# A change to a kernel

A Trainium2 kernel in raw Bass. Each change is traced through the code before it is run; then its result is given, and at the end why.

## The inputs

From the reference program:

~~~python
kernel_name = 'mk_gnn_ffn_d1_gnn_r8_d09e81'
~~~

The reference program's inputs, by name, type and shape:

~~~text
x: float32 [384, 1024]
src: int32 [6144]
dst: int32 [6144]
edge_type_5: int32 [6144]
L0_gnn_edge_type_weights: float32 [4]
L0_gnn_wq: float32 [1024, 1024]
L0_gnn_bq: float32 [1024]
L0_gnn_wk: float32 [1024, 1024]
L0_gnn_bk: float32 [1024]
L0_gnn_wv: float32 [1024, 1024]
L0_gnn_bv: float32 [1024]
L0_gnn_wiq: float32 [1024, 1024]
L0_gnn_biq: float32 [1024]
L0_gnn_wik: float32 [1024, 1024]
L0_gnn_bik: float32 [1024]
L0_gnn_wiv: float32 [1024, 1024]
L0_gnn_biv: float32 [1024]
L0_gnn_wo: float32 [1024, 1024]
L0_gnn_bo: float32 [1024]
L0_ffn_ln_g: float32 [1024]
L0_ffn_ln_b: float32 [1024]
L0_ffn_router_w: float32 [1024, 8]
L0_ffn_eg: float32 [8, 1024]
L0_ffn_eb: float32 [8, 1024]
L0_ffn_W1: float32 [8, 1024, 512]
L0_ffn_b1: float32 [8, 512]
L0_ffn_W2: float32 [8, 1024, 512]
L0_ffn_b2: float32 [8, 512]
L0_ffn_Wo: float32 [8, 512, 1024]
L0_ffn_bo: float32 [8, 1024]
~~~

## The kernel

This version passes the check below. Parts that the changes do not touch are left out, as marked.

~~~python
from contextlib import ExitStack, contextmanager
import numpy as np
import concourse.bass as bass
from concourse import mybir
from concourse.alu_op_type import AluOpType as ALU
F32 = mybir.dt.float32
F32R = mybir.dt.float32r
F16 = mybir.dt.float16
I32 = mybir.dt.int32
U32 = mybir.dt.uint32
ACT = mybir.ActivationFunctionType
AX = mybir.AxisListType.X
P = 128
N = 384
NT = N // P
D = 1024
KT = D // P
# ... lines 18 to 22 left out
NE = 8
# ... lines 24 to 26 left out
NEG = -1e30
BIG = 3.0e38
# ... lines 29 to 31 left out
GNN_CHUNKS = 7 * 4
# ... lines 33 to 36 left out
def expert_order():
    order = []
# ... lines 39 to 53 left out
FIRST = GNN_CHUNKS + 5
# ... lines 55 to 61 left out
def gnn_ffn(nc, x, src, dst, ety, srcb, dstb, ew, wg, bcols, bo, lng, lnb, lnbc_in, rw, egc, ebc, wf, b1, b2, be, out):
    ctx = ExitStack()
    with ctx:
        def sem(name):
            return ctx.enter_context(nc.semaphore(name))
        def psum(name, shape, dt=F32):
            return ctx.enter_context(nc.psum_tensor(name, shape, dt))
        def sb(stack, name, shape, dt):
            return stack.enter_context(nc.sbuf_tensor(name, shape, dt))
# ... lines 71 to 77 left out
        with gnn:
# ... lines 79 to 86 left out
            k_lo = sb(gnn, "k_lo", [P, KT, N], F32R)
# ... lines 88 to 101 left out
            q_hi = sb(gnn, "q_hi", [P, KT, N], F32R)
            q_lo = sb(gnn, "q_lo", [P, KT, N], F32R)
            pr = sb(gnn, "pr", [P, 3, 2, NT, N], F32)
        with ExitStack() as ffn:
# ... lines 106 to 113 left out
            xg_hi = sb(ffn, "xg_hi", [P, 2, KT, P], F32R)
            xg_lo = sb(ffn, "xg_lo", [P, 2, KT, P], F32R)
# ... lines 116 to 130 left out
            xf, u = xfb[:, 0:NT, :], xfb[:, NT, :]
            brow = sb(ffn, "brow", [P, 2 * D], F32R)
            with ExitStack() as router:
                xft = sb(router, "xft", [P, KT, P], F32)
            raws += [raw5[:, :], xfb[:, NT - 1:NT + 1, :].rearrange("p a d -> p (a d)")]
# ... lines 136 to 141 stand in the diff
            egb = sb(ffn, "egb", [P, 2, NE, KT], F32)
            selx = sb(ffn, "selx", [P, 3, P], F32R)
            r8 = sb(ffn, "r8", [P, 12, NT, NE], F32)
            r3 = sb(ffn, "r3", [P, 10, NT], F32)
            sels = sb(ffn, "sels", [P, NE], F32)
            sel16 = sb(ffn, "sel16", [P, NT, NE], F16)
            ones16 = sb(ffn, "ones16", [P, P], F16)
            later16 = sb(ffn, "later16", [P, P], F16)
            slots16 = sb(ffn, "slots16", [P, P], F16)
            tok16 = sb(ffn, "tok16", [P, NT], F16)
            slot_tok = sb(ffn, "slot_tok", [P, NE], U32)
            most = sb(ffn, "most", [P, 1], I32)
            over_cols = sb(ffn, "over_cols", [P, 2, KT], F32)
            lnbc, bw = over_cols[:, 0, :], over_cols[:, 1, :]
# ... lines 156 to 163 left out
        ps = psum("ps", [P, 8, CW])
        B = [ps[:, i, :] for i in range(8)]
        raw_ready = [sem(f"raw_ready{s}") for s in range(RAWS)]
        hi_done, lo_done, chunk_used = sem("hi_done"), sem("lo_done"), sem("chunk_used")
        x_in = [sem(f"x_in{t}") for t in range(NT)]
        edges_in, bias_in, keys_in = sem("edges_in"), sem("bias_in"), [sem("keys_in0"), sem("keys_in1")]
        consts_ready = sem("consts_ready")
        stats_ready, rstd_ready, pool_chain = sem("stats_ready"), sem("rstd_ready"), sem("pool_chain")
        normed, x_turned, x_hi, x_lo = sem("normed"), sem("x_turned"), sem("x_hi"), sem("x_lo")
        dve_chain, act_chain = sem("dve_chain"), sem("act_chain")
        bank_hi, group_evacuated = sem("bank_hi"), sem("group_evacuated")
        types_ready, base_filled, base_ready, base_stored = sem("types_ready"), sem("base_filled"), sem("base_ready"), sem("base_stored")
        places_ready, scattered, mask_in = sem("places_ready"), sem("scattered"), sem("mask_in")
        score_ready, score_max, exp_done = sem("score_ready"), sem("score_max"), sem("exp_done")
        inverse_ready, inverse_last = sem("inverse_ready"), sem("inverse_last")
        normalised, normalised_last = sem("normalised"), sem("normalised_last")
        v_act, v_dve = sem("v_act"), sem("v_dve")
        p_turned, at_act, at_dve = sem("p_turned"), sem("at_act"), sem("at_dve")
        attended, o_hi_done, o_lo_done = sem("attended"), sem("o_hi_done"), sem("o_lo_done")
        proj_ready, resid_in = sem("proj_ready"), sem("resid_in")
        stored = sem("stored")
        ffn_in, rows_in, ffn_consts, rows_ready = sem("ffn_in"), sem("rows_in"), sem("ffn_consts"), sem("rows_ready")
        resid_ready, var_ready, fr_ready, z_ready = sem("resid_ready"), sem("var_ready"), sem("fr_ready"), sem("z_ready")
        xf_turned, xft_ready, logits_ready, z_stored = sem("xf_turned"), sem("xft_ready"), sem("logits_ready"), sem("z_stored")
# ... lines 188 to 193 stand in the diff
            sem("x2_clipped"), sem("silu_done"), sem("h_ready"), sem("h_turned"), sem("ht_hi_done"), sem("ht_lo_done"))
        y_ready, y_stored = sem("y_ready"), [sem("y_stored0"), sem("y_stored1")]
        y_rows_in = [[sem(f"y_rows_in{j}_{t}") for t in range(NT)] for j in range(2)]
        last_oh, last_oh_turned, last_oh_ready = sem("last_oh"), sem("last_oh_turned"), sem("last_oh_ready")
        slot_gates, y_half, y_hi_done, y_lo_done = sem("slot_gates"), sem("y_half"), sem("y_hi_done"), sem("y_lo_done")
        rows_scaled, tile_added, last_summed, out_ready = sem("rows_scaled"), sem("tile_added"), sem("last_summed"), sem("out_ready")
        most_ready, over_raw, over_cols_in = sem("most_ready"), [sem(f"over_raw{s}") for s in range(3)], sem("over_cols_in")
        over_w_hi, over_w_lo, over_expert, over_z_in = sem("over_w_hi"), sem("over_w_lo"), sem("over_expert"), sem("over_z_in")
        over_sel, over_turned, over_hi, over_lo = sem("over_sel"), sem("over_turned"), sem("over_hi"), sem("over_lo")
        over_up, over_clipped, over_silu, over_h = sem("over_up"), sem("over_clipped"), sem("over_silu"), sem("over_h")
        over_scaled, over_h_turned, over_h_hi, over_h_lo, over_down, over_added = (
            sem("over_scaled"), sem("over_h_turned"), sem("over_h_hi"), sem("over_h_lo"), sem("over_down"), sem("over_added"))
        over_dve = sem("over_dve")
# ... lines 207 to 222 left out
        last_slots = hi[SLOT[UP_LAST]][:, D:D + 2 * NT * P].rearrange("p (e t s) -> p e t s", e=2, t=NT)
        y_hi = [hi[SLOT[c]][:, 0:D] for c in (UP_LAST, UP_LAST + 1)]
        y_lo = [lo[SLOT[c]][:, 0:D] for c in (UP_LAST, UP_LAST + 1)]
        slot_gate = r3[:, 7, 0:2]
# ... lines 227 to 232 stand in the diff
            if group >= 10:
                return [B[1], B[7], B[3]] if group == 10 else B[4:7]
            return [B[3], B[7], B[0], B[1]] if group % 2 == 0 else [B[2], B[4], B[5], B[6]]
        def wait_evacuated(engine, m):
# ... lines 237 to 249 left out
        def crowded(engine, at_end=None):
# ... lines 251 to 259 left out
        def _(sp):
            xv = x.rearrange("(t p) d -> p t d", p=P)
            for t in range(NT):
                sp.dma_start(xin[:, t, :], xv[:, t, :]).then_inc(x_in[t], 16)
            def load(c):
                if raw_before(c) is not None:
                    wait_lo(sp, raw_before(c))
                srcw = wg[c] if c < GNN_CHUNKS else wf[EXPERT_ORDER[c - GNN_CHUNKS][0], EXPERT_ORDER[c - GNN_CHUNKS][1]]
                sp.dma_start(raws[RAW[c]], srcw).then_inc(raw_ready[RAW[c]], 16)
            for c in range(GNN_CHUNKS):
                load(c)
                if c == 3:
                    sp.wait_ge(base_ready, 1)
                    sp.dma_start(mask_rows, mask8[:, :, :]).then_inc(base_stored, 16)
            sp.wait_ge(score_ready, NT * HEADS)
            for t in range(NT):
                sp.dma_start(xres[:, t, :], xv[:, t, :]).then_inc(resid_in, 16)
            for a, b in ((bob, bo), (lngb, lng), (lnbb, lnb)):
                sp.dma_start(a, b.partition_broadcast(P)).then_inc(resid_in, 16)
            load(GNN_CHUNKS)
            load(GNN_CHUNKS + 1)
            sp.wait_ge(rows_in, 1)
            for a, b in ((rws[:, :, :], rw), (lnbc, lnbc_in), (egb[:, 0, :, :], egc), (egb[:, 1, :, :], ebc)):
                sp.dma_start(a, b).then_inc(ffn_in, 16)
            for r in (0, 32):
                for a, cut in ((b1, slice(0, CW)), (b2, slice(CW, 2 * CW)), (be, slice(D, 2 * D))):
                    sp.dma_start(brow_f[r:r + NE, cut], a).then_inc(ffn_in, 16)
            for c in (GNN_CHUNKS + 2, GNN_CHUNKS + 4, GNN_CHUNKS + 5):
                load(c)
            sp.wait_ge(rows_ready, 1)
            load(GNN_CHUNKS + 3)
            for t in range(NT):
                sp.wait_ge(z_ready, t + 1)
                sp.dma_start(zbuf[t * P:(t + 1) * P, :], xf[:, t, :]).then_inc(z_stored, 16)
                if t == 1:
# ... lines 295 to 301 stand in the diff
            stores = 0
            for c in range(XF_FREE, CHUNKS):
                if stores < LAST[0] and c == min(f0(stores + 2) + 8, CHUNKS - 1):
# ... lines 305 to 311 stand in the diff
                sp.wait_ge(over_sel, e + 1)
                for j in range(EXP_CHUNKS):
                    if j >= 3:
                        sp.wait_ge(over_w_lo, e * EXP_CHUNKS + (j - 2))
                    sp.dma_start(raws[j % 3], wf[bass.ds(e, 1), j].rearrange("o p c -> (o p) c")).then_inc(over_raw[j % 3], 16)
                for j, a in enumerate((egc, ebc)):
                    sp.dma_start(over_cols[:, j, :], a[:, bass.ds(e, 1), :].rearrange("p o k -> p (o k)")).then_inc(over_cols_in, 16)
                for t in range(1, NT):
                    if t > 1:
                        sp.wait_ge(over_turned, e * (NT - 1) + (t - 1))
                    sp.dma_start(xg[:, 1, :], zbuf[t * P:(t + 1) * P, :]).then_inc(over_z_in, 16)
            for n in range(2 * NT):
                rows, cut = slice(n % NT * P, (n % NT + 1) * P), slice(n // NT * CW, (n // NT + 1) * CW)
                sp.wait_ge(out_ready, n + 1)
                sp.dma_start(out[rows, cut], xres[:, n % NT, cut]).then_inc(stored, 16)
            sp.wait_ge(stored, 16 * 2 * NT)
        @block.gpsimd
        def _(pool):
            chain = [0]
            def link(ins):
                chain[0] += 1
                ins.then_inc(pool_chain, 1)
                pool.wait_ge(pool_chain, chain[0])
# ... lines 335 to 343 left out
            link(pool.memset(mask8[:, :, :], NEG))
            for t in range(NT):
                pool.wait_ge(stats_ready, t + 1)
                link(pool.tensor_scalar(rs[:, t:t + 1], mv[:, t, 1:2], EPS, None, ALU.add))
                ins = pool.tensor_tensor(rs[:, 3 + t:4 + t], rs[:, t:t + 1], halfneg, ALU.pow)
                if t < 2:
                    link(ins)
                    link(pool.tensor_tensor(nmr[:, t:t + 1], mv[:, t, 0:1], rs[:, 3 + t:4 + t], ALU.mult))
                    ins = pool.tensor_scalar(nmr[:, t:t + 1], nmr[:, t:t + 1], -1.0, None, ALU.mult)
# ... lines 353 to 369 left out
            pool.memset(ones16[:, :], 1.0).then_inc(ffn_consts, 1)
            link(pool.memset(later16[:, :], 1.0))
            pool.affine_select(out=later16[:, :], in_=later16[:, :], compare_op=ALU.is_gt, fill=0.0, base=0,
                               pattern=[[1, P]], channel_multiplier=-1).then_inc(ffn_consts, 1)
            pool.iota(slots16[:, :], pattern=[[1, P]], base=0, channel_multiplier=0,
                      allow_small_or_imprecise_dtypes=True).then_inc(ffn_consts, 1)
            pool.iota(tok16[:, :], pattern=[[P, NT]], base=0, channel_multiplier=1,
                      allow_small_or_imprecise_dtypes=True).then_inc(ffn_consts, 1)
            pool.iota(r8[:, 10, :, :], pattern=[[0, NT], [-1, NE]], base=NE, channel_multiplier=0,
                      allow_small_or_imprecise_dtypes=True).then_inc(ffn_consts, 1)
            pool.iota(r8[:, 11, :, :], pattern=[[0, NT], [CAP, NE]], base=0, channel_multiplier=0,
                      allow_small_or_imprecise_dtypes=True).then_inc(ffn_consts, 1)
            def add_bias(t):
                pool.tensor_tensor(xres[:, t, :], xres[:, t, :], bob, ALU.add).then_inc(resid_ready, 1)
            for p in range(PAIRS):
                for a in range(2):
                    for i in range(2):
                        if a == 0:
                            pool.wait_ge(inverse_ready, 2 * p + i + 1)
                        pool.tensor_scalar(pr[:, p % 3, a, i, :], pr[:, p % 3, a, i, :], rinv[:, p % 3, i, a:a + 1], None,
                                           ALU.mult).then_inc(normalised, 1)
# ... lines 391 to 397 left out
            for t in range(NT):
# ... lines 399 to 402 left out
                pool.tensor_tensor(fr[:, t, 5:6], fr[:, t, 3:4], fr[:, t, 6:7], ALU.mult).then_inc(fr_ready, 1)
# ... lines 404 to 406 left out
                                        in_offset=bass.IndirectOffsetOnAxis(ap=rows_u[:, j, t:t + 1], axis=0)).then_inc(y_rows_in[j][t], 16)
            def gather_tokens(e, par):
                pool.indirect_dma_start(out=xg[:, par, :], out_offset=None, in_=zbuf[:, :],
# ... lines 410 to 423 stand in the diff
                    pool.wait_ge(xg_lo_done, 2 * e + 2)
                    gather_tokens(e + 2, e % 2)
                if e == NE - 1:
# ... lines 427 to 431 left out
                if e == NE - 1:
# ... lines 433 to 435 left out
                    for n in (4, 5):
                        t, j = GATHERS[n]
                        pool.wait_ge(rows_scaled, n - 3)
                        ins = pool.tensor_tensor(xres[:, t, :], xres[:, t, :], yg[:, YG_SLOT[n], :], ALU.add)
# ... lines 440 to 442 left out
                if 1 <= e < NE - 2:
                    pool.wait_ge(chunk_used, f0(e) + 5)
                    select(e + 2, (e + 2) % 3)
        @block.scalar
        def _(act):
# ... lines 448 to 462 left out
            def link(ins):
                chain[0] += 1
                ins.then_inc(act_chain, 1)
                act.wait_ge(act_chain, chain[0])
            for t in range(2):
                act.wait_ge(rstd_ready, t + 1)
                act.activation(xin[:, t, :], xin[:, t, :], ACT.Identity, scale=rs[:, 3 + t:4 + t], bias=nmr[:, t:t + 1]).then_inc(normed, 1)
# ... lines 470 to 493 left out
            for i in range(12):
# ... lines 495 to 503 left out
                if i == 0:
                    act.wait_ge(bias_in, 32)
                    link(act.activation(ewb[:, 1, :], ewb[:, 0, :], ACT.Abs))
                    link(act.activation(ewb[:, 1, :], ewb[:, 1, :], ACT.Exp, scale=-1.0))
# ... lines 508 to 539 left out
            for t in range(NT):
                if t:
                    act.wait_ge(logits_ready, t)
                for a in range(2):
                    act.wait_ge(xf_turned, 2 * t + a + 1)
                    act.activation(xft[:, 4 * a:4 * a + 4, :].rearrange("p k n -> p (k n)"), B[6 + a], ACT.Copy).then_inc(xft_ready, 1)
                if t:
                    split_hi((30, 32)[t - 1])
                act.wait_ge(fr_ready, 2 * t + 2)
# ... lines 549 to 557 stand in the diff
                        act.wait_ge(dve_scaled, 1)
                        act.sem_inc(xg_scaled, 1)
                        act.activation(xg_hi[:, par, 4:8, :].rearrange("p k n -> p (k n)"), xg[:, par, CW:D], ACT.Copy).then_inc(xg_hi_done, 1)
                        continue
                    act.wait_ge(xg_turned, 2 * e + a + 1)
                    for k in range(4 * a, 4 * a + 4):
                        ins = act.activation(xg[:, par, k * P:(k + 1) * P], B[5 + a][:, (k % 4) * P:(k % 4 + 1) * P],
                                             ACT.Identity, scale=egb[:, 0, e, k:k + 1], bias=egb[:, 1, e, k:k + 1])
                    ins.then_inc(xg_scaled, 1)
                    act.wait_ge(xg_scaled, 2 * e + a + 1)
                    act.activation(xg_hi[:, par, 4 * a:4 * a + 4, :].rearrange("p k n -> p (k n)"), xg[:, par, a * CW:(a + 1) * CW],
                                   ACT.Copy).then_inc(xg_hi_done, 1)
            def silu(e):
                act.wait_ge(x2_clipped, e + 1)
                act.activation(sg[:, :], x2c[:, :], ACT.Silu).then_inc(silu_done, 1)
            def turned_hi(e, par):
# ... lines 574 to 579 stand in the diff
                    turned_hi(e - 1, (e - 1) % 2)
                for k in nxt[0:3]:
                    if k:
                        split_hi(k)
# ... lines 584 to 596 left out
            act.activation(y_hi[0], y[:, 0, :], ACT.Copy, scale=slot_gate[:, 0:1]).then_inc(y_hi_done, 1)
            act.wait_ge(most_ready, 1)
            for n in (4, 5):
                t, j = GATHERS[n]
                act.wait_ge(y_rows_in[j][t], 16)
                act.activation(yg[:, YG_SLOT[n], :], yg[:, YG_SLOT[n], :], ACT.Copy, scale=r3[:, 8 + j, t:t + 1]).then_inc(rows_scaled, 1)
            for half in range(2):
                act.wait_ge(y_half, half + 1)
                act.wait_ge(chunk_used, UP_LAST + 2)
                act.activation(y_hi[1][:, half * CW:(half + 1) * CW], y[:, 1, half * CW:(half + 1) * CW], ACT.Copy,
                               scale=slot_gate[:, 1:2]).then_inc(y_hi_done, 1)
            with crowded(act) as e:
# ... lines 609 to 613 left out
                for t in range(1, NT):
                    step = e * (NT - 1) + t
                    act.wait_ge(over_turned, step)
                    for k in range(KT):
                        ins = act.activation(xg[:, 0, k * P:(k + 1) * P], B[5 + k // 4][:, (k % 4) * P:(k % 4 + 1) * P],
                                             ACT.Identity, scale=over_cols[:, 0, k:k + 1], bias=over_cols[:, 1, k:k + 1])
# ... lines 620 to 627 left out
        def _(dve):
            chain = [0]
            def link(ins):
                chain[0] += 1
                ins.then_inc(dve_chain, 1)
                dve.wait_ge(dve_chain, chain[0])
            def split_lo(c):
                dve.wait_ge(hi_done, c + 1)
                dve.tensor_tensor(lo[SLOT[c]][:, :], raws[RAW[c]], f32(hi[SLOT[c]][:, :]), ALU.subtract).then_inc(lo_done, 1)
# ... lines 637 to 641 left out
            def x_norm(t):
                dve.wait_ge(rstd_ready, t + 1)
                dve.wait_ge(normed, t)
                dve.tensor_scalar(xin[:, t, :], xin[:, t, :], mv[:, t, 0:1], rs[:, 3 + t:4 + t], ALU.subtract, ALU.mult).then_inc(normed, 1)
# ... lines 646 to 698 left out
            def duplicates(q):
# ... lines 700 to 714 left out
                dve.tensor_tensor(bits[:, 1, part], colf[:, 2, part], colf[:, 3, part], ALU.add).then_inc(places_ready, 1)
            def maxima(p, i, heads=(0, 1)):
                if p >= 3 and i == 0:
                    dve.wait_ge(p_turned, 6 * (p - 2))
                for a in heads:
                    n = NT * p + i
                    dve.wait_ge(score_ready, 2 * n + a + 1)
                    dve.tensor_tensor_reduce(out=pr[:, p % 3, a, i, :], in0=SCORES[n % 2][a][:, 0:N], in1=mask8[:, i, :],
                                             scale=-SCALE8, scalar=BIG, op0=ALU.add, op1=ALU.min,
# ... lines 724 to 728 left out
            def normalise_last(p):
                dve.wait_ge(inverse_last, p + 1)
                for a in range(2):
                    dve.tensor_scalar(pr[:, p % 3, a, NT - 1, :], pr[:, p % 3, a, NT - 1, :], rinv[:, p % 3, NT - 1, a:a + 1], None,
                                      ALU.mult).then_inc(normalised_last, 1)
# ... lines 734 to 762 left out
            for p in range(PAIRS + 1):
                if p == 0:
                    inverse(1, 1)
                elif p + 1 < PAIRS:
# ... lines 767 to 781 left out
                if p >= 1:
                    dve.wait_ge(o_hi_done, p)
                    dve.scalar_tensor_tensor(out=t_lo[:, p - 1, :], in0=SUMMED[:, 0:N], scalar=gbias[:, 5, p - 1:p], in1=f32(t_hi[:, p - 1, :]),
                                             op0=ALU.add, op1=ALU.subtract).then_inc(o_lo_done, 1)
                if p == PAIRS - 1:
                    split_lo(OUT_LAST - 2)
            split_lo(OUT_LAST - 1)
            split_lo(OUT_LAST)
            split_lo(GNN_CHUNKS)
# ... lines 791 to 795 left out
            def centre(t, h):
                cut = slice(h * CW, (h + 1) * CW)
                dve.scalar_tensor_tensor(out=u[:, cut], in0=xres[:, t, cut], scalar=fmv[:, t, 0:1], in1=lngb[:, cut],
                                         op0=ALU.subtract, op1=ALU.mult).then_inc(u_ready, 1)
# ... lines 800 to 809 stand in the diff
                v, a, b = fmv[:, t, 1:2], fr[:, t, 2:3], fr[:, t, 0:1]
                link(dve.bn_aggr(fmv[:, t, 0:2], xstat[:, t, :, :].rearrange("p a b -> p (a b)")))
                if t:
                    dve.wait_ge(xf_turned, 2 * t)
                centre(t, 0)
# ... lines 815 to 825 stand in the diff
                                              op0=ALU.mult, op1=ALU.add))
                both_stats(xf[:, t, :], xstat[:, t, :, :], fmv[:, t, 2:4])
                link(dve.tensor_scalar(fr[:, t, 3:4], fmv[:, t, 2:3], -1.0, None, ALU.mult))
                dve.tensor_scalar(fr[:, t, 1:2], fmv[:, t, 3:4], EPS, None, ALU.add).then_inc(var_ready, 1)
                if t == 0:
                    dve.wait_ge(ffn_in, 16 * 10)
                    link(dve.tensor_copy(brow[:, :], brow_f[:, :]))
# ... lines 833 to 872 stand in the diff
                    link(dve.tensor_tensor(tmp[early], oh[early], pos[early], ALU.mult))
                    link(dve.tensor_reduce(r3[:, 5, :], tmp[early], AX, ALU.add))
                    link(dve.tensor_tensor(tmp[early], oh[early], first_row[early], ALU.mult))
                    link(dve.tensor_reduce(r3[:, 6, :], tmp[early], AX, ALU.add))
                    link(dve.scalar_tensor_tensor(out=r3[:, 3 + j, :], in0=r3[:, 5, :], scalar=float(CAP - 1),
                                                  in1=r3[:, 6, :], op0=ALU.min, op1=ALU.add))
                dve.tensor_copy(rows_u[:, :, :], r3[:, 3:5, :]).then_inc(rows_u_ready, 1)
            def gate_columns():
                dve.wait_ge(gates_ready, 1)
                link(dve.tensor_tensor(over_gate, oh1, wide(r3[:, 8, :]), ALU.mult))
                link(dve.tensor_tensor(tmp, oh2, wide(r3[:, 9, :]), ALU.mult))
                link(dve.tensor_tensor(tmp, tmp, over_gate, ALU.add))
                link(dve.scalar_tensor_tensor(out=over_gate, in0=pos, scalar=float(CAP), in1=tmp, op0=ALU.is_ge, op1=ALU.mult))
                link(dve.scalar_tensor_tensor(out=gates, in0=pos, scalar=float(CAP), in1=tmp, op0=ALU.is_lt, op1=ALU.mult))
                for j, oh in enumerate((oh1, oh2)):
                    link(dve.tensor_tensor(tmp[early], oh[early], gates[early], ALU.mult))
                    link(dve.tensor_reduce(r3[:, 8 + j, :], tmp[early], AX, ALU.add))
                dve.tensor_copy(most[:, :], r3[:, 2, 0:1]).then_inc(most_ready, 1)
            def tokens_lo(e, par):
                for a in range(2):
                    half = slice(4 * a, 4 * a + 4)
                    dve.wait_ge(xg_hi_done, 2 * e + a + 1)
                    dve.tensor_tensor(xg_lo[:, par, half, :].rearrange("p k n -> p (k n)"), xg[:, par, a * CW:(a + 1) * CW],
                                      f32(xg_hi[:, par, half, :]).rearrange("p k n -> p (k n)"), ALU.subtract).then_inc(xg_lo_done, 1)
            def hidden_lo(e, par):
                dve.wait_ge(ht_hi_done, e + 1)
                dve.tensor_tensor(ht_lo[:, par, :, :].rearrange("p k n -> p (k n)"), B[2],
                                  f32(ht_hi[:, par, :, :]).rearrange("p k n -> p (k n)"), ALU.subtract).then_inc(ht_lo_done, 1)
            def store_y(e, par):
                dve.wait_ge(chunk_used, f0(e + 1) + 6 if e < NE - 1 else CHUNKS)
                if e >= 2:
                    dve.wait_ge(y_stored[par], 16 * (e // 2))
                dve.tensor_scalar(y[:, par, :].rearrange("p (a n) -> p a n", a=2), ps[:, 3:5, :], 10000.0, -10000.0,
                                  ALU.min, ALU.max).then_inc(y_ready, 1)
            dve.wait_ge(xg_turned, 2)
            for k in range(4, 8):
                ins = dve.tensor_scalar(xg[:, 0, k * P:(k + 1) * P], B[6][:, (k % 4) * P:(k % 4 + 1) * P],
# ... lines 910 to 915 stand in the diff
                nxt = [k if FIRST <= k < CHUNKS else None for k in range(f0(e) + 3, f0(e) + 9)]
                if e:
                    hidden_lo(e - 1, (e - 1) % 2)
                if e >= 2:
                    store_y(e - 2, e % 2)
                if nxt[0]:
                    split_lo(nxt[0])
                if e == NE - 1:
                    wait_lo(dve, UP_LAST)
                    for j in range(2):
                        for t in range(NT):
                            ins = dve.tensor_scalar(last_rows[:, j, t, :], slots16[:, :], posm[:, t, LAST[j]:LAST[j] + 1], None, ALU.is_equal)
                    ins.then_inc(last_oh, 1)
                if nxt[1]:
                    split_lo(nxt[1])
# ... lines 931 to 938 left out
                if nxt[2]:
                    split_lo(nxt[2])
# ... lines 941 to 946 left out
                link(dve.tensor_tensor(hh[:, :], B[0], sg[:, :], ALU.mult))
                dve.tensor_scalar(hh[:, :], hh[:, :], 10000.0, -10000.0, ALU.min, ALU.max).then_inc(h_ready, 1)
                for k in nxt[3:6]:
                    if k:
                        split_lo(k)
            def add_rows(n):
                t, j = GATHERS[n]
                dve.wait_ge(y_rows_in[j][t], 16)
                link(dve.scalar_tensor_tensor(out=xres[:, t, :], in0=yg[:, YG_SLOT[n], :], scalar=r3[:, 8 + j, t:t + 1],
                                              in1=xres[:, t, :], op0=ALU.mult, op1=ALU.add))
            def y_rest(e, cut):
                dve.scalar_tensor_tensor(out=y_lo[e][:, cut], in0=y[:, e, cut], scalar=slot_gate[:, e:e + 1], in1=f32(y_hi[e][:, cut]),
                                         op0=ALU.mult, op1=ALU.subtract).then_inc(y_lo_done, 1)
# ... lines 960 to 975 left out
            for half in range(2):
                for t in range(NT):
# ... lines 978 to 980 left out
                    dve.tensor_tensor(xres[:, t, halves[half]], xres[:, t, halves[half]], B[SUM_BANKS[t][half]],
                                      ALU.add).then_inc(out_ready, 1)
            dve.wait_ge(out_ready, 2 * NT)
            with crowded(dve) as e:
                dve.tensor_copy(fr[:, :, 7:8], over_gate[:, :, bass.ds(e, 1)])
                dve.tensor_copy(selx[:, 0, :], sels[:, bass.ds(e, 1)].to_broadcast([P, P])).then_inc(over_sel, 1)
# ... lines 987 to 990 left out
                for t in range(1, NT):
# ... lines 992 to 998 left out
                    dve.tensor_tensor(hh[:, :], B[0], sg[:, :], ALU.mult).then_inc(over_dve, 1)
# ... lines 1000 to 1008 left out
                    dve.scalar_tensor_tensor(out=xres[:, t, :], in0=y[:, 0, :], scalar=fr[:, t, 7:8],
                                             in1=xres[:, t, :], op0=ALU.mult, op1=ALU.add).then_inc(over_added, 1)
                    dve.wait_ge(over_added, step)
        @block.tensor
        def _(pe):
# ... lines 1014 to 1017 left out
            def keep_busy(times, bank=B[1]):
                for _ in range(times):
                    pe.matmul(bank[:, 0:P], ident[:, :], ident[:, :], start=True, stop=True)
# ... lines 1021 to 1097 left out
            def first_half():
                for n, (s, m) in enumerate(((0, 0), (0, 1), (1, 0))):
# ... lines 1100 to 1106 left out
                    for b in range(4):
                        if n == 0 and b >= 2:
                            pe.wait_ge(x_lo, b - 1)
                        for k in range(CK):
                            ins = pe.matmul(banks(0)[b][:, 0:N], weight(0, k, slice(b * P, (b + 1) * P))[s], (xt_hi, xt_lo)[m][:, k, :],
                                            start=n == 0 and k == 0, stop=False)
                ins.then_inc(chunk_used, 1)
            keep_busy(4, B[3])
            first_half()
            half(0, range(CK, KT))
# ... lines 1117 to 1142 left out
            def router_turn(t, ks):
                for k in ks:
                    if k % 4 == 0:
                        pe.wait_ge(u_ready, 2 * t + k // 4 + 1)
                        if t:
                            pe.wait_ge(xft_ready, 2 * (t - 1) + k // 4 + 1)
                    ins = pe.transpose(B[6 + k // 4][:, (k % 4) * P:(k % 4 + 1) * P], u[:, k * P:(k + 1) * P], ident[:, :])
                    if k % 4 == 3:
                        ins.then_inc(xf_turned, 1)
                    if t == NT - 1 and k == 0:
                        ins.then_inc(chunk_used, 1)
            def router_logits(t, ks):
                for k in ks:
                    if t == 0 and k == 0:
                        pe.wait_ge(ffn_in, 16 * 10)
                    if k % 4 == 0:
                        pe.wait_ge(xft_ready, 2 * t + k // 4 + 1)
# ... lines 1160 to 1165 stand in the diff
                    for k in range(KT):
                        if t == 0:
# ... lines 1168 to 1208 stand in the diff
                        ins.then_inc(xg_turned, 1)
            def up(bank, e, par, c, cols):
                pe.matmul(bank, selx[:, e % 3, :], brow[:, cols], start=True, stop=False)
                for part in range(2):
                    wait_lo(pe, c + part)
                    pe.wait_ge(xg_lo_done, 2 * e + part + 1)
                    for kk in range(CK):
                        k = CK * part + kk
                        ins = three(bank, (xg_hi[:, par, k, :], xg_lo[:, par, k, :]), weight(c + part, kk), False, k == KT - 1)
                    ins.then_inc(chunk_used, 1)
            def down(e, par, c):
# ... lines 1220 to 1222 left out
                for part in range(2):
                    cols = slice(D + part * CW, D + (part + 1) * CW)
                    pe.matmul(B[3 + part], selx[:, e % 3, :], brow[:, cols], start=True, stop=False)
                for part in range(2):
                    wait_lo(pe, c + part)
                    for k in range(HT):
                        ins = three(B[3 + part], (ht_hi[:, par, k, :], ht_lo[:, par, k, :]), weight(c + part, k), False, k == HT - 1)
                    ins.then_inc(chunk_used, 1)
            def turn_hidden(e):
                pe.wait_ge(h_ready, e + 1)
                if e:
                    pe.wait_ge(ht_lo_done, e)
# ... lines 1235 to 1241 stand in the diff
                c = up_chunks(e)
                pe.wait_ge(sel_set, e + 1)
# ... lines 1244 to 1249 stand in the diff
                    pe.wait_ge(h_ready, e)
                up(B[0], e, par, c + 2, slice(0, CW))
                if e:
                    down(e - 1, 1 - par, c + 4)
                turn_hidden(e)
            pe.wait_ge(last_oh, 1)
            pe.wait_ge(xg_scaled, 2 * NE)
# ... lines 1257 to 1259 left out
            for j in range(2):
                for t in range(NT):
                    ins = pe.matmul(B[7][:, j:j + 1], last_rows[:, j, t, :], gates[:, t, LAST[j]:LAST[j] + 1], start=t == 0, stop=t == NT - 1)
# ... lines 1263 to 1279 left out
            def over_sum(bank, act_hi, act_lo, tiles, chunk0, bias_cols):
                pe.matmul(bank, selx[:, 0, :], brow[:, bias_cols], start=True, stop=False)
                for k in range(tiles):
                    s, w = chunk0 + k // CK, slice(k % CK * CW, (k % CK + 1) * CW)
                    ins = three(bank, (act_hi[:, 0, k, :], act_lo[:, 0, k, :]), (hi[s][:, w], lo[s][:, w]), False, k == tiles - 1)
# ... lines 1285 to 1287 left out
            with crowded(pe) as e:
                pe.wait_ge(over_sel, e + 1)
                pe.wait_ge(over_w_lo, e * EXP_CHUNKS + EXP_CHUNKS)
                for t in range(1, NT):
# ... lines 1292 to 1295 left out
                    for k in range(KT):
# ... lines 1297 to 1300 left out
                    over_sum(B[0], xg_hi, xg_lo, KT, 2, slice(0, CW)).then_inc(over_up, 1)
# ... lines 1302 to 1307 left out
                    over_sum(B[4], ht_hi, ht_lo, HT, 5, slice(D + CW, 2 * D)).then_inc(over_down, 1)
# ... lines 1309 to 1343 left out
~~~

## The check

Each version is built for the chip and then run in the instruction-level simulator with its race detector on. The run must end, and the outputs must be finite and agree with the reference within bounds. A version can fail by a data race, a semaphore race, a deadlock, NaN or inf, wrong values, a read of memory that it has not written, or a refusal by the build. The simulator fills memory that was never written with NaN and refuses most reads of bytes that still belong to an earlier tile.

## Change 1, to the kernel above

~~~diff
--- before.py
+++ after.py
@@ -136,6 +136,7 @@
             hh = sb(ffn, "hh", [P, CW], F32)
             with ExitStack() as router2:
                 slot_oh = sb(router2, "slot_oh", [P, NE, NT, P], F16)
+                first_oh = sb(router2, "first_oh", [P, NT, P], F32)
             ht_hi = sb(ffn, "ht_hi", [P, 2, HT, P], F32R)
             ht_lo = sb(ffn, "ht_lo", [P, 2, HT, P], F32R)
             rws = sb(ffn, "rws", [P, KT, NE], F32)
@@ -188,6 +189,7 @@
         gap_ready, gates_ready, sel_ready, pos_ready = sem("gap_ready"), sem("gates_ready"), sem("sel_ready"), sem("pos_ready")
         slot_oh_ready, tok_summed, tok_ready, rows_u_ready = sem("slot_oh_ready"), sem("tok_summed"), sem("tok_ready"), sem("rows_u_ready")
         u_ready, bw_ready, dve_scaled = sem("u_ready"), sem("bw_ready"), sem("dve_scaled")
+        first_oh_ready = sem("first_oh_ready")
         gathered, sel_set = [sem("gathered0"), sem("gathered1")], sem("sel_set")
         xg_turned, xg_scaled, xg_hi_done, xg_lo_done = sem("xg_turned"), sem("xg_scaled"), sem("xg_hi_done"), sem("xg_lo_done")
         x2_clipped, silu_done, h_ready, h_turned, ht_hi_done, ht_lo_done = (
@@ -227,6 +229,7 @@
         lg, eq, ranked, oh1, gates, oh2, pos, tmp, posm, over_gate = (r8[:, j, :, :] for j in range(10))
         SUM_BANKS = [(0, 1), (5, 6), (2, 7)]
         LOGITS = [B[0][:, 0:NE], B[0][:, NE:2 * NE], B[3][:, 4 * NE:5 * NE]]
+        BIASED = B[1][:, 2 * P:2 * P + NE]
         TOK_BANK = [B[2], B[4]] + [B[7]] * (NE - 2)
         SCORES, TURNED, SUMMED = [(B[0], B[2]), (B[1], B[7])], B[4:7], B[3]
         def banks(group):
@@ -295,7 +298,7 @@
                     load(GNN_CHUNKS + 6)
                     sp.wait_ge(var_ready, 2 * NT)
                     load(LNB_FREE)
-            sp.wait_ge(gathered[0], 16)
+            sp.wait_ge(gathered[1], 16)
             def y_store(e, par):
                 sp.wait_ge(y_ready, e + 1)
                 sp.dma_start(ybuf[e * CAP:(e + 1) * CAP, :], y[:, par, :]).then_inc(y_stored[par], 16)
@@ -305,7 +308,7 @@
                     y_store(stores, stores % 2)
                     stores += 1
                 if c == XF_FREE:
-                    sp.wait_ge(sel_set, 1)
+                    sp.wait_ge(xg_turned, 2)
                 load(c)
             with crowded(sp, at_end=(over_added, NE * (NT - 1))) as e:
                 sp.wait_ge(over_expert, e + 1)
@@ -410,14 +413,12 @@
                                         in_offset=bass.IndirectOffsetOnAxis(ap=slot_tok[:, e:e + 1], axis=0)).then_inc(gathered[par], 16)
             def select(e, slot):
                 pool.tensor_copy(selx[:, slot, :], sels[:, e:e + 1].to_broadcast([P, P])).then_inc(sel_set, 1)
+            select(0, 0)
             pool.wait_ge(z_stored, 16 * NT)
             pool.wait_ge(tok_ready, 1)
-            gather_tokens(0, 0)
+            gather_tokens(1, 1)
+            select(1, 1)
             pool.wait_ge(tok_ready, 2)
-            gather_tokens(1, 1)
-            select(0, 0)
-            select(1, 1)
-            pool.wait_ge(tok_ready, 3)
             select(2, 2)
             for e in range(NE):
                 if e < NE - 2:
@@ -549,9 +550,6 @@
                 act.activation(xf[:, t, :], xf[:, t, :], ACT.Identity, scale=fr[:, t, 6:7], bias=fr[:, t, 5:6]).then_inc(z_ready, 1)
                 for c in ((29,), (31,), ())[t]:
                     split_hi(c)
-            act.wait_ge(gap_ready, 1)
-            act.activation(r3[:, 8, :], r3[:, 7, :], ACT.Sigmoid)
-            act.activation(r3[:, 9, :], r3[:, 7, :], ACT.Sigmoid, scale=-1.0).then_inc(gates_ready, 1)
             def scale_tokens(e, par):
                 for a in range(2):
                     if e == 0 and a == 1:
@@ -574,6 +572,9 @@
                 act.wait_ge(h_turned, e + 1)
                 act.activation(ht_hi[:, par, :, :].rearrange("p k n -> p (k n)"), B[2], ACT.Copy).then_inc(ht_hi_done, 1)
             scale_tokens(0, 0)
+            act.wait_ge(gap_ready, 1)
+            act.activation(r3[:, 8, :], r3[:, 7, :], ACT.Sigmoid)
+            act.activation(r3[:, 9, :], r3[:, 7, :], ACT.Sigmoid, scale=-1.0).then_inc(gates_ready, 1)
             for e in range(NE):
                 nxt = [k if FIRST <= k < CHUNKS else None for k in range(f0(e) + 3, f0(e) + 9)]
                 if e:
@@ -800,10 +801,50 @@
             def scale_logits(t):
                 link(dve.scalar_tensor_tensor(out=lg[:, t, :], in0=LOGITS[t], scalar=fr[:, t, 4:5], in1=bw,
                                               op0=ALU.mult, op1=ALU.add))
+            order, first_row = r8[:, 10, :, :], r8[:, 11, :, :]
+            m1, m2, mx = r3[:, 0, :], r3[:, 1, :], r3[:, 2, :]
+            def wide(v, tiles=NT):
+                return v.unsqueeze(2).to_broadcast([P, tiles, NE])
+            def largest_of_two(values, top, onehot):
+                two = slice(0, 2)
+                link(dve.tensor_reduce(top[:, two], values[:, two, :], AX, ALU.max))
+                link(dve.tensor_tensor(eq[:, two, :], values[:, two, :], wide(top[:, two], 2), ALU.is_equal))
+                link(dve.tensor_tensor(ranked[:, two, :], eq[:, two, :], order[:, two, :], ALU.mult))
+                link(dve.tensor_reduce(mx[:, two], ranked[:, two, :], AX, ALU.max))
+                link(dve.tensor_tensor(onehot[:, two, :], ranked[:, two, :], wide(mx[:, two], 2), ALU.is_equal))
+            def largest_of_last(values, top, onehot):
+                link(dve.tensor_reduce(top[:, 2:3], values[:, 2, :], AX, ALU.max))
+                link(dve.scalar_tensor_tensor(out=ranked[:, 2, :], in0=values[:, 2, :], scalar=top[:, 2:3], in1=order[:, 2, :],
+                                              op0=ALU.is_equal, op1=ALU.mult))
+                link(dve.tensor_reduce(mx[:, 2:3], ranked[:, 2, :], AX, ALU.max))
+                link(dve.tensor_scalar(onehot[:, 2, :], ranked[:, 2, :], mx[:, 2:3], None, ALU.is_equal))
+            def select_experts(tiles, largest):
+                largest(lg, m1, oh1)
+                link(dve.scalar_tensor_tensor(out=gates[:, tiles, :], in0=oh1[:, tiles, :], scalar=NEG, in1=lg[:, tiles, :],
+                                              op0=ALU.mult, op1=ALU.add))
+                largest(gates, m2, oh2)
+                dve.tensor_tensor(sel16[:, tiles, :], oh1[:, tiles, :], oh2[:, tiles, :], ALU.add).then_inc(sel_ready, 1)
+            def places(tiles, n):
+                dve.wait_ge(sel_ready, n)
+                link(dve.tensor_scalar(tmp[:, tiles, :], sel16[:, tiles, :], -1024.0, 1024.0, ALU.mult, ALU.add))
+                dve.wait_ge(pos_ready, n)
+                link(dve.tensor_tensor(posm[:, tiles, :], B[3][:, tiles.start * NE:tiles.stop * NE].rearrange("p (t e) -> p t e", e=NE),
+                                       tmp[:, tiles, :], ALU.add))
+                for t in range(tiles.start, tiles.stop):
+                    ins = dve.tensor_scalar(first_oh[:, t, :], slots16[:, :], posm[:, t, 0:1], None, ALU.is_equal)
+                ins.then_inc(first_oh_ready, 1)
             for t in range(NT):
                 dve.wait_ge(resid_ready, t + 1)
                 for h in range(2):
                     cut = slice(h * CW, (h + 1) * CW)
+                    if t == NT - 1 and h == 1:
+                        dve.wait_ge(ffn_consts, 6)
+                        dve.wait_ge(bw_ready, 1)
+                        link(dve.tensor_copy(bw, BIASED))
+                        for r in range(NT - 1):
+                            dve.wait_ge(logits_ready, r + 1)
+                            scale_logits(r)
+                        select_experts(slice(0, 2), largest_of_two)
                     dve.wait_ge(proj_ready, 2 * t + h + 1)
                     link(dve.tensor_tensor(xres[:, t, cut], xres[:, t, cut], B[2 * t + h], ALU.add))
                     link(dve.bn_stats(xstat[:, t, h, :], xres[:, t, cut]))
@@ -815,11 +856,6 @@
                 link(dve.tensor_scalar(a, v, EPS, EPS, ALU.add, ALU.mult))
                 dve.tensor_tensor(b, a, v, ALU.add).then_inc(var_ready, 1)
                 centre(t, 1)
-                if t == NT - 1:
-                    dve.wait_ge(bw_ready, 1)
-                    link(dve.tensor_copy(bw, B[2][:, NE:2 * NE]))
-                    for r in range(NT - 1):
-                        scale_logits(r)
                 dve.wait_ge(u_ready, 2 * t + 2)
                 dve.wait_ge(fr_ready, 2 * t + 1)
                 link(dve.scalar_tensor_tensor(out=xf[:, t, :], in0=u[:, :], scalar=fr[:, t, 4:5], in1=lnbb[:, :],
@@ -833,40 +869,22 @@
                     dve.tensor_tensor(brow[32:48, :], brow_f[32:48, :], f32(brow[32:48, :]), ALU.subtract).then_inc(rows_ready, 1)
                 elif t == 1:
                     split_lo(GNN_CHUNKS + 1)
-            order, first_row = r8[:, 10, :, :], r8[:, 11, :, :]
-            m1, m2, mx = r3[:, 0, :], r3[:, 1, :], r3[:, 2, :]
-            def wide(v):
-                return v.unsqueeze(2).to_broadcast([P, NT, NE])
-            def largest(values, top, onehot):
-                link(dve.tensor_reduce(top, values, AX, ALU.max))
-                link(dve.tensor_tensor(eq, values, wide(top), ALU.is_equal))
-                link(dve.tensor_tensor(ranked, eq, order, ALU.mult))
-                link(dve.tensor_reduce(mx, ranked, AX, ALU.max))
-                link(dve.tensor_tensor(onehot, ranked, wide(mx), ALU.is_equal))
-            dve.wait_ge(ffn_consts, 6)
+            places(slice(0, 2), 1)
             dve.wait_ge(logits_ready, NT)
             scale_logits(NT - 1)
-            largest(lg, m1, oh1)
-            link(dve.scalar_tensor_tensor(out=gates, in0=oh1, scalar=NEG, in1=lg, op0=ALU.mult, op1=ALU.add))
-            largest(gates, m2, oh2)
-            dve.tensor_tensor(sel16[:, :, :], oh1, oh2, ALU.add).then_inc(sel_ready, 1)
+            select_experts(slice(2, 3), largest_of_last)
+            places(slice(2, 3), 2)
             dve.tensor_tensor(r3[:, 7, :], m1, m2, ALU.subtract).then_inc(gap_ready, 1)
-            dve.wait_ge(sel_ready, 1)
-            link(dve.tensor_scalar(tmp, sel16[:, :, :], -1024.0, 1024.0, ALU.mult, ALU.add))
-            dve.wait_ge(pos_ready, 1)
-            link(dve.tensor_copy(pos, B[3][:, 0:NT * NE].rearrange("p (t e) -> p t e", t=NT)))
-            link(dve.tensor_tensor(posm, pos, tmp, ALU.add))
-            for e in range(NE):
+            def slot_columns(e):
                 for t in range(NT):
                     ins = dve.tensor_scalar(slot_oh[:, e, t, :], slots16[:, :], posm[:, t, e:e + 1], None, ALU.is_equal)
                 ins.then_inc(slot_oh_ready, 1)
-                if e < 2:
-                    dve.wait_ge(tok_summed, e + 1)
-                    dve.tensor_copy(slot_tok[:, e:e + 1], TOK_BANK[e][:, e:e + 1]).then_inc(tok_ready, 1)
+            slot_columns(1)
+            dve.wait_ge(tok_summed, 1)
+            dve.tensor_copy(slot_tok[:, 1:2], TOK_BANK[1][:, 1:2]).then_inc(tok_ready, 1)
+            dve.wait_ge(pos_ready, 3)
+            link(dve.tensor_copy(pos, B[3][:, 0:NT * NE].rearrange("p (t e) -> p t e", t=NT)))
             dve.tensor_reduce(r3[:, 2, 0:1], B[3][:, NT * NE:(NT + 1) * NE], AX, ALU.max)
-            dve.wait_ge(tok_summed, NE)
-            dve.tensor_copy(slot_tok[:, 2:NE], B[7][:, 2:NE]).then_inc(tok_ready, 1)
-            split_lo(FIRST - 3)
             early = (slice(None), slice(None), slice(0, LAST[0]))
             def row_columns():
                 for j, oh in enumerate((oh1, oh2)):
@@ -910,6 +928,11 @@
                                         egb[:, 0, 0, k:k + 1], egb[:, 1, 0, k:k + 1], ALU.mult, ALU.add)
             ins.then_inc(dve_scaled, 1)
             tokens_lo(0, 0)
+            for e in range(2, NE):
+                slot_columns(e)
+            split_lo(FIRST - 3)
+            dve.wait_ge(tok_summed, NE - 1)
+            dve.tensor_copy(slot_tok[:, 2:NE], B[7][:, 2:NE]).then_inc(tok_ready, 1)
             split_lo(FIRST - 2)
             split_lo(FIRST - 1)
             for e in range(NE):
@@ -1160,6 +1183,21 @@
                     ins = pe.matmul(LOGITS[t], xft[:, k, :], rws[:, k, :], start=k == 0, stop=k == KT - 1)
                 if k == KT - 1:
                     ins.then_inc(logits_ready, 1)
+            def bias_logits(ks):
+                for k in ks:
+                    ins = pe.matmul(BIASED, lnbc[:, k:k + 1].to_broadcast([P, P]), rws[:, k, :], start=k == 0, stop=k == KT - 1)
+                if k == KT - 1:
+                    ins.then_inc(bw_ready, 1)
+            def positions(t):
+                for j in range(t + 1):
+                    ins = pe.matmul(B[3][:, t * NE:(t + 1) * NE], ones16[:, :] if j < t else later16[:, :], sel16[:, j, :],
+                                    start=j == 0, stop=j == t)
+                return ins
+            def first_tokens(k, tiles):
+                for t in tiles:
+                    ins = pe.matmul(B[5 + k // 4][:, (k % 4) * P:(k % 4 + 1) * P], xf[:, t, k * P:(k + 1) * P], first_oh[:, t, :],
+                                    start=k % 4 == 0 and t == 0, stop=t == NT - 1, skip_group_check=True)
+                return ins
             for t in range(NT):
                 tok = slice(t * P, (t + 1) * P)
                 for h in range(2):
@@ -1168,41 +1206,51 @@
                             wait_lo(pe, 24 + 2 * h + k // CK)
                             if h == 0:
                                 pe.wait_ge(o_lo_done, k + 1)
-                        elif h == 0 and k >= 5:
-                            router_turn(t - 1, (2 * k - 10, 2 * k - 9))
-                        elif h == 1 and k == 0:
-                            router_turn(t - 1, (6, 7))
-                        elif h == 1 and 3 <= k < 7:
-                            router_logits(t - 1, (2 * k - 6, 2 * k - 5))
+                        elif h == 0 and k >= 4:
+                            router_turn(t - 1, (2 * k - 8, 2 * k - 7))
+                        elif h == 1 and 1 <= k < 5:
+                            router_logits(t - 1, (2 * k - 2, 2 * k - 1))
+                            if t == 1:
+                                bias_logits((2 * k - 2, 2 * k - 1))
                         ins = three(B[2 * t + h], (t_hi[:, k, tok], t_lo[:, k, tok]), weight(24 + 2 * h + k // CK, k % CK),
                                     k == 0, k == KT - 1)
                         if t == NT - 1 and (h, k) in ((0, CK), (1, 0), (1, CK - 1)):
                             ins.then_inc(chunk_used, 1)
                     ins.then_inc(proj_ready, 1)
-            for k in range(KT):
-                ins = pe.matmul(B[2][:, NE:2 * NE], lnbc[:, k:k + 1].to_broadcast([P, P]), rws[:, k, :], start=k == 0, stop=k == KT - 1)
-            ins.then_inc(bw_ready, 1)
+            pe.wait_ge(sel_ready, 1)
+            pe.wait_ge(ffn_consts, 6)
+            positions(0)
+            positions(1).then_inc(pos_ready, 1)
+            keep_busy(7)
             router_turn(NT - 1, range(KT))
             router_logits(NT - 1, range(KT))
-            keep_busy(6)
-            pe.wait_ge(sel_ready, 1)
-            pe.wait_ge(ffn_consts, 6)
-            for t in range(NT):
-                for j in range(t + 1):
-                    ins = pe.matmul(B[3][:, t * NE:(t + 1) * NE], ones16[:, :] if j < t else later16[:, :], sel16[:, j, :],
-                                    start=j == 0, stop=j == t)
+            pe.wait_ge(first_oh_ready, 1)
+            pe.wait_ge(z_ready, 2)
+            for k in range(6):
+                first_tokens(k, (0, 1))
+            pe.wait_ge(sel_ready, 2)
+            positions(2).then_inc(pos_ready, 1)
+            for k in range(6, KT):
+                first_tokens(k, (0, 1))
             for j in range(NT):
                 ins = pe.matmul(B[3][:, NT * NE:(NT + 1) * NE], ones16[:, :], sel16[:, j, :], start=j == 0, stop=j == NT - 1)
             ins.then_inc(pos_ready, 1)
-            for e in range(NE):
-                pe.wait_ge(slot_oh_ready, e + 1)
+            pe.wait_ge(first_oh_ready, 2)
+            pe.wait_ge(z_ready, NT)
+            for k in range(KT):
+                ins = first_tokens(k, (2,))
+                if k % 4 == 3:
+                    ins.then_inc(xg_turned, 1)
+            def token_sum(e):
                 for t in range(NT):
                     ins = pe.matmul(TOK_BANK[e][:, e:e + 1], slot_oh[:, e, t, :], tok16[:, t:t + 1], start=t == 0, stop=t == NT - 1)
                 ins.then_inc(tok_summed, 1)
+            pe.wait_ge(slot_oh_ready, 1)
+            token_sum(1)
+            keep_busy(8)
             def turn_tokens(e, par):
-                pe.wait_ge(gathered[par], 16 * (e // 2 + 1))
-                if e:
-                    pe.wait_ge(xg_scaled, 2 * e)
+                pe.wait_ge(gathered[par], 16 * ((e + 1) // 2))
+                pe.wait_ge(xg_scaled, 2 * e)
                 for k in range(KT):
                     ins = pe.transpose(B[5 + k // 4][:, (k % 4) * P:(k % 4 + 1) * P], xg[:, par, k * P:(k + 1) * P], ident[:, :])
                     if k % 4 == 3:
@@ -1235,7 +1283,6 @@
                 for k in range(HT):
                     ins = pe.transpose(B[2][:, k * P:(k + 1) * P], hh[:, k * P:(k + 1) * P], ident[:, :])
                 ins.then_inc(h_turned, 1)
-            turn_tokens(0, 0)
             pe.wait_ge(rows_ready, 1)
             for e in range(NE):
                 par = e % 2
@@ -1244,6 +1291,10 @@
                 if e:
                     pe.wait_ge(x2_clipped, e)
                 up(B[1], e, par, c, slice(CW, 2 * CW))
+                if e == 0:
+                    for later_e in range(2, NE):
+                        pe.wait_ge(slot_oh_ready, later_e)
+                        token_sum(later_e)
                 if e + 1 < NE:
                     turn_tokens(e + 1, 1 - par)
                 if e:
~~~

### Trace

1. Hunks in order.
   - SBUF: adds `first_oh` [P, NT, P] F32 in `router2`, after `slot_oh`.
   - Semaphore `first_oh_ready`; `BIASED` = B[1] columns 256 to 263.
   - SP: waits `gathered[1]` instead of `gathered[0]`, and `xg_turned` 2 before the `XF_FREE` load.
   - Pool: `select(0, 0)` moves up, expert 0's gather goes, and `tok_ready` now counts to 2.
   - ACT: the gate sigmoids move behind `scale_tokens(0, 0)`.
   - DVE: selection splits into tiles 0–1 and tile 2; logits 0 and 1 are scaled inside t=2, h=1; `places` builds `first_oh`; the slot columns split.
   - PE: router work shifts one k earlier; `bias_logits`, `positions` and `first_tokens` (B[5], B[6]) are new; token sums split; `gathered` counts change.

2. Does `first_oh` fit its overlay? `slot_oh` takes 8·3·128·2 = 6144 bytes and `first_oh` 1536, ending at 7680. `turn_hidden` fills `B[2][:, k * P...]` for HT tiles and ACT copies the whole bank, so HT is 4. `ht_hi` and `ht_lo` are then 4096 bytes each, and `rws` starts at 8192, clear of the overlay. `ht_hi` is first written after `h_turned` 1, which PE posts after every `token_sum`. `first_oh` was last read earlier still, so the overlay is safe.

3. Is the `XF_FREE` load early? That raw buffer covers `xfb[:, NT - 1:NT + 1, :]`, which is xf tile 2 and `u`. `gathered[1]` ≥ 16 follows Pool's `z_stored, 16 * NT`, so the store of tile 2 is done. `xg_turned` 2 follows `first_tokens(7, (2,))`, the last PE read. Both readers are covered.

4. Gather counts: e=1 waits 16·1 on `gathered[1]`, e=2 waits 16 on `gathered[0]`, e=3 waits 32, e=7 waits 64. Gathers 1, 3, 5, 7 and 2, 4, 6 supply them. Gather 2 needs `tok_ready` 2 and `xg_lo_done` 2, and both arrive.

5. Is there a cycle at expert 0? DVE runs `tokens_lo(0, 0)`, slot columns 2 to 7 and `split_lo(FIRST - 3)`, then waits `tok_summed` 7. PE posts those sums after `up(B[1], 0, ...)`, which needs the first two chunks, `sel_set` 1 and `xg_lo_done` 2, all earlier. `slot_oh_ready` reaches 2 for expert 2 and 7 for expert 7, matching `later_e`. ACT reaches `dve_scaled` before the sigmoids, and no printed DVE call to `gate_columns` stands before that scaling; the call itself lies in left-out lines. No cycle is printed.

6. Does `first_tokens` compute the turned rows? lhsT is xf [token, d] and rhs is [token, slot], giving [d, slot]. Only `k % 4 == 0 and t == 0` starts; by the Trainium skill's PSUM page that clears the bank's bits, later columns overwrite, and t=1, 2 add. No other group opens in B[5] or B[6] meanwhile. B[5]'s projection was read before `first_oh_ready` 1, and B[6]'s ACT copy before `xft_ready` 6. Empty slots become zero rows, which stay finite. `z_ready` 2 and NT cover the reads of xf.

7. `BIASED`: B[1] held the t=0, h=1 projection. PE passed `u_ready` 1 before t=1, h=1, and `centre(0, 0)` follows the linked read of B[1]. `rws` and `lnbc` are covered by `ffn_in` 160. `keep_busy(7)` writes B[1] only after `sel_ready` 1, which follows the copy of `bw`. This place is ordered.

8. Early logits. At t=2, h=1 DVE waits `bw_ready` 1 and `logits_ready` 1, both met during PE's t=1, then runs `scale_logits(0)`, reading `B[0][:, 0:NE]`. What is PE doing? It posted `proj_ready` 5 at the end of t=2, h=0 and continues into h=1. At k=1 to 4 it runs `router_logits(1, ...)`, writing `LOGITS[1] = B[0][:, NE:2 * NE]`. Does any wait hold it behind DVE's read? Its waits are `xft_ready` 3 and 4. Those come from ACT after `xf_turned` 3 and 4, and in turn from `u_ready` 3 and 4, posted in DVE's t=1. None depends on `scale_logits(0)`. The bytes are disjoint, but the bank and all 128 partitions are shared. The same skill page says a TensorE write and a VectorE access to one bank and quadrant at once collide, disjoint columns included, with nothing arbitrating. Before the change, `bw_ready` came after both logit groups, so the read was ordered.

9. Can the two meet in time? After `proj_ready` 5 DVE does one 512-wide add, `bn_stats` and an eight-column copy, while PE streams k=0 and then interleaves router logits through k=4. The windows fall together plausibly.

10. The same pattern in B[3]. After `positions(1)` PE runs `keep_busy(7)`, `router_turn(2)` and `router_logits(2)`, writing `B[3][:, 4 * NE:5 * NE]`. DVE's `places(slice(0, 2), 1)` reads `B[3]` columns 0 to 15 after `pos_ready` 1. The logits need only `xft_ready` 5 and 6, reached through `u_ready` 5 and 6, and DVE posts those before `places`. Nothing orders that read against the write.

11. Again: `places(slice(2, 3), 2)` reads `B[3]` columns 16 to 23 after `pos_ready` 2. PE runs `first_tokens` for k=6, 7 and then writes `B[3][:, NT * NE:(NT + 1) * NE]` with no wait between. The third logits read, by contrast, is closed by PE's `sel_ready` 2.

12. Byte-level hazards elsewhere: `posm`, `tmp` and `sel16` writes are linked or waited on, and the final `pos` copy waits `pos_ready` 3, after which B[3] rests. Operands are legal: one PSUM input per DVE instruction, F32 matmul operands of matching type.

13. Weighing: values, counts and overlays hold. Three places leave a DVE read and a PE write of one PSUM bank unordered, B[0] first and B[3] twice. If the detector judges PSUM by bank, the B[0] pair is met first. If it judged by bytes only, the version would pass, and that is the remaining doubt. The forecast is a race reported on a PSUM bank.

Verdict before the run: it fails with a data race (chance of passing: 38 in 100).

### Result

The version failed with a data race.

~~~text
PsumBankConflict: PSUM bank conflict (core 0): DVE READ(ps) and the earlier PE WRITE(ps) both use PSUM bank 0, partitions 0-31, and nothing orders them: the earlier instruction is PE instruction #1668 and engine DVE is only synchronized with PE instructions through #1648.
Prior Instruction I-4603 :  PE Matmult out=[dt.float32@ps_set+8:[[4096, 128], [1, 8]]] in=[dt.float32@rws_set+56:[[64, 128], [1, 8]], dt.float32@xft_set+896:[[1024, 128], [1, 128]]] start_tensor_calc=False stop_tensor_calc=True tile_size=(128, 128) tile_position=(0, 0)  update:S[logits_ready]++1
Current Instruction I-2138 : DVE TensorScalarPtr wait:S[logits_ready]>=1 out=[dt.float32@r8_set:[[288, 128], [1, 8]]] in=[dt.float32@ps_set:[[4096, 128], [1, 8]], dt.float32@fr_set+4:[[24, 128], [1, 1]], dt.float32@over_cols_set+8:[[16, 128], [1, 8]]] op0=AluOpType.mult reverse0=False op1=AluOpType.add reverse1=False apply_transpose=False is_tensor_scalar_addr=False is_scalar_tensor_tensor=True is_tensor_tensor_scan=False negate_second_output=False  update:S[dve_chain]++1
~~~

## Trying a fix

Step 8 found this fault: PE #1668 writes `ps_set+8`, which is `LOGITS[1]`, while I-2138 reads `LOGITS[0]` after `logits_ready` 1, synchronized through #1648. Steps 10 and 11 name the same slip in B[3]. The repair must order or separate all three pairs.

~~~diff
--- before.py
+++ after.py
@@ -229,5 +229,5 @@
         lg, eq, ranked, oh1, gates, oh2, pos, tmp, posm, over_gate = (r8[:, j, :, :] for j in range(10))
         SUM_BANKS = [(0, 1), (5, 6), (2, 7)]
-        LOGITS = [B[0][:, 0:NE], B[0][:, NE:2 * NE], B[3][:, 4 * NE:5 * NE]]
+        LOGITS = [B[0][:, 0:NE], B[0][:, NE:2 * NE], B[0][:, 2 * NE:3 * NE]]
         BIASED = B[1][:, 2 * P:2 * P + NE]
         TOK_BANK = [B[2], B[4]] + [B[7]] * (NE - 2)
@@ -843,5 +843,5 @@
                         link(dve.tensor_copy(bw, BIASED))
                         for r in range(NT - 1):
-                            dve.wait_ge(logits_ready, r + 1)
+                            dve.wait_ge(logits_ready, NT - 1)
                             scale_logits(r)
                         select_experts(slice(0, 2), largest_of_two)
@@ -1233,8 +1233,8 @@
             for k in range(6, KT):
                 first_tokens(k, (0, 1))
+            pe.wait_ge(first_oh_ready, 2)
             for j in range(NT):
                 ins = pe.matmul(B[3][:, NT * NE:(NT + 1) * NE], ones16[:, :], sel16[:, j, :], start=j == 0, stop=j == NT - 1)
             ins.then_inc(pos_ready, 1)
-            pe.wait_ge(first_oh_ready, 2)
             pe.wait_ge(z_ready, NT)
             for k in range(KT):
~~~

Both early logits are now read after PE's last write of them. The third group moves to B[0], where `sel_ready` 1 orders it behind those reads and `sel_ready` 2 closes its own. The count matmuls follow `first_oh_ready` 2, hence the read in `places`. PE can reach `logits_ready` 2 and DVE `first_oh_ready` 2 without each other's later work, so no cycle appears. Left-out lines and faults hidden behind the first remain the doubt. Chance of passing: 77 in 100.

The patched version passed the check.

The run reported no fault on the paths that it executed with these inputs; the patched version was not run on a chip. The patch cures the reported pair. No run tested its two `B[3]` hunks alone. It gives up scaling tile 0's logits during tile 1's, and holds the count matmuls until `first_oh_ready` 2. They could instead stand between PE's wait for `sel_ready` 2 and `positions(2)`, if their increment of `pos_ready` does not move with them: there it would raise the count to 2 before `positions(2)` is done, and `places` waits for 2.

## Why change 1 failed

The deciding rule is the checker's bank and partition test. The Trainium skill's PSUM page agrees: a TensorE write and a VectorE read of one bank and quadrant at once raise `PSUM_COLLISION`, even at disjoint columns, and mostly return wrong data. Before the change, `bw_ready` followed both logit groups on PE and so protected the read. A chip is exposed whenever the two overlap; that overlap was not run.

The trace in hindsight. Step 8 decided it. The result settles step 13's doubt: the checker judges by bank and partitions, not by bytes.

Steps 10 and 11 named two further pairs in `B[3]`. They hold in the code, but the message does not show them. The patched version has neither: the third logits lie in `B[0]`, and the total is written after `first_oh_ready` 2.

Step 12 is false in "after which B[3] rests": `down` writes `B[3 + part]` again, ordered behind `h_ready` 1.

Step 1 is inexact in "router work shifts one k earlier": the turns move one k earlier, but the logits move two, from k = 3 to 6 to k = 1 to 4.

Step 5 rested partly on left-out lines, as it said; step 9's overlap in time was a guess.

To carry over. When a PSUM read is moved earlier or its wait lowered, list every access by another engine to the same bank and quadrant, other columns included, and find the wait that orders each one before or behind the read. Here those accesses were TensorE writes; a ScalarE read or write counts as well.
